# A change to a kernel

A Trainium2 kernel in raw Bass. Each change is traced through the code before it is run; then its result is given, and at the end why.

## The inputs

From the reference program:

~~~python
kernel_name = 'mk_hybrid_d1_jaxref_r8_098fc5'
~~~

The reference program's inputs, by name, type and shape:

~~~text
L0_attn_a_x: float32 [2, 1024, 128]
L0_attn_a_w_in: float32 [384, 128]
L0_attn_a_kernel_offsets: float32 [16, 16]
L0_attn_a_kernel_amplitudes: float32 [16, 16]
L0_attn_a_kernel_sharpness: float32 [16, 16]
L0_attn_b_W_in: float32 [128, 772]
L0_attn_b_conv_w: float32 [4, 512]
L0_attn_b_conv_b: float32 [512]
L0_attn_b_dt_bias: float32 [4]
L0_attn_b_A_log: float32 [4]
L0_attn_b_D: float32 [4]
L0_attn_b_norm_w: float32 [256]
L0_attn_b_W_out: float32 [256, 128]
L0_ffn_router_w: float32 [64, 128]
L0_ffn_correction_bias: float32 [64]
L0_ffn_up_w: float32 [64, 128, 64]
L0_ffn_down_w: float32 [64, 64, 128]
L0_ffn_shared_up_w: float32 [128, 256]
L0_ffn_shared_down_w: float32 [256, 128]
~~~

## The kernel

This version passes the check below. Parts that the changes do not touch are left out, as marked.

~~~python
import math
import struct
from contextlib import ExitStack
import concourse.bass as bass
from concourse import mybir
ALU = mybir.AluOpType
ACT = mybir.ActivationFunctionType
AX_X = mybir.AxisListType.X
F32 = mybir.dt.float32
BF16 = mybir.dt.bfloat16
F16 = mybir.dt.float16
F32R = mybir.dt.float32r
P = 128
D = 128
T = 2048
NT = T // P
BANK = 512
NQ = T // BANK
QT = BANK // P
LN_EPS = 1e-5
class Chain:
    def __init__(self, eng, sem, base=0):
        self.eng, self.sem, self.base, self.n = eng, sem, base, 0
# ... lines 24 to 27 left out
    def sync(self):
        self.eng.wait_ge(self.sem, self.base + self.n)
# ... lines 30 to 36 left out
    def sb(self, name, shape, dt=F32, ctx=None):
        return (ctx or self.ctx).enter_context(self.nc.sbuf_tensor(name, shape, dt))
# ... lines 39 to 50 left out
def allot_constants(m):
    m.ident = m.sb("ident", [P, P])
    m.identb = m.sb("identb", [P, P], BF16)
    m.flip_sum = m.sb("flip_sum", [P, 64], F16)
    m.pick = m.sb("pick", [P, 4, 9])
    m.upto = m.sb("upto", [P, P])
    m.after = m.sb("after", [P, P])
# ... lines 58 to 69 left out
def constants_turn(m, pool):
    nc = m.nc
    for t in (m.identb, m.flip_sum, m.pick):
# ... lines 73 to 76 left out
    pool_select(m, m.flip_sum[:], [[1, 64]], -63, ALU.not_equal, 1.0, 1).then_inc(m.turn_made, 1)
    pool.wait_ge(m.turn_made, 6)
    pool_select(m, m.flip_sum[:], [[1, 64]], -127, ALU.not_equal, 1.0, 1).then_inc(m.turn_made, 1)
# ... lines 80 to 86 left out
class LayerNorm:
    def __init__(self, m, tag, xn, xnT, bank):
        self.m, self.xn, self.xnT, self.bank = m, xn, xnT, bank
# ... lines 90 to 128 left out
    def tensor_quarter(self, pe, q):
# ... lines 130 to 132 left out
        for k in range(QT):
            last = self.m.nc.tensor.transpose(self.bank(q)[:, k * P:(k + 1) * P],
                                              self.xn[:, QT * q + k, :], self.m.ident[:])
        last.then_inc(self.turned, 1)
E_ALL = 64
# ... lines 138 to 149 left out
QH = NQ // HALVES
# ... lines 151 to 153 left out
HID_SLOTS = 4
# ... lines 155 to 164 left out
def weave(main, side):
    side = iter(side)
    due = next(side, None)
    for k, _ in enumerate(main):
        while due is not None and due <= k + 1:
            due = next(side, None)
    while due is not None:
# ... lines 172 to 196 left out
class Router:
# ... lines 198 to 201 left out
    def load(self, eng, router_w, correction_bias):
        eng.dma_start(self.rw[:], router_w).then_inc(self.rw_in, 16)
        eng.dma_start(self.cbias[:], correction_bias.rearrange("(a e) -> a e", a=1).broadcast_to([P, E_ALL])
                      ).then_inc(self.cbias_in, 16)
class FfnHead:
    def __init__(self, m, tag, b, tiles, router, xh, xl, c_rows, banks, plan, entry=None, spare=False):
# ... lines 208 to 211 left out
        self.before = None
# ... lines 213 to 220 left out
    def enter(self, eng, key):
        if key in self.entry:
            eng.wait_ge(*self.entry[key])
# ... lines 224 to 228 left out
    def tensor_program(self, pe):
        m, nc, t, at, router = self.m, self.m.nc, self.t, self.plan, self.router
        for j in range(QH):
            yield at.turn[j]
            pe.wait_ge(self.norm.norm, QT * (j + 1))
            self.enter(pe, "turn")
            for k in range(QT):
                last = nc.tensor.transpose(self.turn_bank[j][:, k * P:(k + 1) * P], t.xn[:, QT * j + k, :], m.ident[:])
            last.then_inc(self.turned, 1)
        for k in range(HT // 2):
            yield at.logits[k]
            if k == 0:
                pe.wait_ge(self.xnT_ready, QH)
                if self.before is None:
# ... lines 243 to 246 left out
            for tile in (2 * k, 2 * k + 1):
                last = nc.tensor.matmul(self.logit_bank[:, tile * E_ALL:(tile + 1) * E_ALL],
                                        t.xnT[:, tile * P:(tile + 1) * P], router.rwT[:], start=True, stop=True)
        last.then_inc(self.logits_ready, 1)
        yield at.newton + 8
        pe.wait_ge(self.rc_ready, 1)
        for k in range(QT):
            last = nc.tensor.transpose(self.c_bank[:, k * P:(k + 1) * P], t.rc[:, k, :, :].rearrange("p a e -> p (a e)"),
                                       m.ident[:])
        last.then_inc(self.rcT_done, 1)
    def scalar_program(self, a):
        nc, t, at = self.m.nc, self.t, self.plan
        yield at.var
        self.norm.scalar_root(a)
        yield at.score
# ... lines 262 to 270 left out
        yield at.root
        a.wait_ge(self.c_ready, 1)
        nc.scalar.activation(t.root, t.masked, ACT.Sqrt).then_inc(self.root_ready, 1)
    def pool_program(self, pool):
        if not self.spare:
            return
        nc, t, at = self.m.nc, self.t, self.plan
        for j in range(QH):
            yield at.turn[j]
            cols = slice(j * BANK, (j + 1) * BANK)
# ... lines 281 to 285 left out
    def vector_program(self, v):
        nc, t, at, router = self.m.nc, self.t, self.plan, self.router
        tt, ts = nc.vector.tensor_tensor, nc.vector.tensor_scalar
        yield at.var
        self.enter(v, "var")
        self.norm.vector_variance(v, 0)
        yield at.rows[0]
# ... lines 293 to 295 left out
        yield at.rows[1]
        self.norm.vector_rows(v, self.b * HT + QT, QT)
        for j in range(QH):
            cols = slice(j * BANK, (j + 1) * BANK)
            yield at.turn[j]
# ... lines 301 to 304 left out
            if not self.spare:
                yield at.turn[j] + 1
# ... lines 307 to 310 left out
        yield at.logits[0]
        if self.before is None:
# ... lines 313 to 316 left out
        place = at.route
        def more():
            nonlocal place
            place += at.every
# ... lines 321 to 323 left out
        if self.before is None:
# ... lines 325 to 386 left out
        place = at.newton
# ... lines 388 to 401 left out
        yield at.newton + 9
# ... lines 403 to 415 left out
def moe_ffn(m, tag, router_w, correction_bias, c_rows, first_done=False, out=None):
    nc = m.nc
    with ExitStack() as stage:
        m.stage = stage
        def sb(name, shape, dt=F32):
            return m.sb(f"{tag}_{name}", shape, dt, stage)
# ... lines 422 to 434 left out
        tiles = HeadTiles(sb, sb("xn", [P, HT, D])[:], sb("xnT", [D, TH])[:], [four[:, k, :, :] for k in range(4)])
# ... lines 436 to 464 left out
        def pe_units(pe):
            def up(unit):
                n, cols = unit.n, slice(unit.j * BANK, (unit.j + 1) * BANK)
# ... lines 468 to 471 left out
                for k, (w, x) in enumerate(((m.wu_h, xh[unit.b]), (m.wu_h, xl[unit.b]), (m.wu_l, xh[unit.b]))):
                    last = nc.tensor.matmul(hid[:, n % HID_SLOTS, :], w[:, unit.pp, :], x[:, cols],
                                            start=(k == 0), stop=(k == 2))
                last.then_inc(u.up_done, 1)
            def down(unit):
# ... lines 477 to 480 left out
                for k, (w, x) in enumerate(((m.wd_h, act_h), (m.wd_h, act_l), (m.wd_l, act_h))):
                    last = nc.tensor.matmul(acc[:, unit.j, :], w[:, unit.pp, :], x[:, s, :],
                                            start=(unit.pp == 0 and k == 0), stop=(unit.pp == NPAIRS - 1 and k == 2),
                                            skip_group_check=True)
                last.then_inc(u.down_done, 1)
# ... lines 486 to 493 left out
        def pe_tail(pe):
            for q in range(NQ):
                yield tail_place(q) + 4
                pe.wait_ge(u.outT_ready, q + 1)
                for k in range(QT):
                    last = nc.tensor.transpose(misc[:, q % QH, k * P:(k + 1) * P], outT[:, q % QH, k * P:(k + 1) * P],
                                               m.ident[:])
                last.then_inc(u.out_turned, 1)
# ... lines 502 to 530 left out
        def dve_units(v):
            for unit in map(Unit, range(ALL_UNITS)):
# ... lines 533 to 536 left out
                if k is None:
# ... lines 538 to 545 left out
        def dve_tail(v):
            for q in range(NQ):
# ... lines 548 to 551 left out
                if out is None:
# ... lines 553 to 555 left out
            if out is None:
                v.wait_ge(u.stats_taken, NT)
        def stage_program(head, units, tail, eng):
            def side():
                yield from head(heads[1], eng)
                yield from tail(eng)
            if heads[0]:
                run(head(heads[0], eng))
            weave(units(eng), side())
        with nc.Block() as block:
            @block.sync
            def _(sp):
# ... lines 568 to 574 left out
                if out is None:
# ... lines 576 to 591 left out
HD = D // HEADS
KERNELS = 16
BATCH = 2
L = T // BATCH
LT = L // P
G4 = 4
HEAD_GROUPS = HEADS // G4
ITERS = BATCH * HEAD_GROUPS
PIECES = 3
TERMS = ((0, 1), (0, 2), (0, 0), (1, 0), (2, 0), (1, 1))
QK_ROWS = len(TERMS) * HD
HALF = P // 2
MAX_W = 2 * L - P
COL_W = 2 * L - HALF
CHUNKS = 4
CW = COL_W // CHUNKS
STEPS = 2 * LT
ALL_STEPS = STEPS * ITERS
SLOTS = 3
OUT_COLS = G4 * (HD + 1)
# ... lines 612 to 615 left out
MAXIMA = G4 * LT // 2
# ... lines 617 to 621 left out
def step_columns(s, u):
    lh, mb = s // LT, LT - 1 - s % LT
    return lh * BANK - mb * P - u * HALF + L - HALF
class Pair:
    def __init__(self, n):
        self.n, self.phase, p = n, n // PHASE_PAIRS, n % PHASE_PAIRS
        self.it, self.lh = self.phase // 2, self.phase % 2
        self.b, self.g = self.it % BATCH, self.it // BATCH
        self.hp, self.lbq, self.mh = p // 8, p % 8 // 2, p % 2
        self.lb = self.lh * (LT // 2) + self.lbq
        self.last = p == PHASE_PAIRS - 1
def pairs_of_step(S):
    return [n for n in (AHEAD + 2 * S, AHEAD + 2 * S + 1) if n < PHASE_PAIRS * PHASES]
def phase_turned_in(S):
    return S // LT + 1 if S % LT == LT - 2 and S // LT + 1 < PHASES else None
def phase_out_in(S):
    return S // LT - 1 if S % LT == 2 and S >= LT else None
class Slots:
    def __init__(self):
# ... lines 641 to 645 left out
        for S in range(ALL_STEPS):
            pairs = pairs_of_step(S)
            if phase_out_in(S) is not None:
                self.take(("out", phase_out_in(S)), 1)
            for n in pairs[:1]:
                self.take(("pair", n), 2)
            if phase_turned_in(S) is not None:
                self.take(("maxima", phase_turned_in(S)), 1)
            for n in pairs[1:]:
# ... lines 655 to 657 left out
        self.out_bank = self.pairs_over % SLOTS
        self.others = [k for k in range(SLOTS) if k != self.out_bank]
# ... lines 660 to 663 left out
    def out(self, phase):
        at = self.start["out", phase]
        return (self.out_bank, at) if at >= self.pairs_over else (at % SLOTS, at + 1 - SLOTS)
class RowNorm:
    def __init__(self, m, tag, xn, t0, n, first=0):
        self.m, self.xn, self.tiles, self.first = m, xn, range(t0, t0 + n), first
        self.cut = slice(t0, t0 + n)
# ... lines 671 to 709 left out
def attention(m, x, w_in, offsets, amplitudes, sharpness, up_w, down_w, shared_up_w, shared_down_w,
              router_w, correction_bias, c_rows, early):
    nc = m.nc
    with ExitStack() as stage:
        before = ExitStack()
        m.stage = before
        def pre(name, shape, dt=F32):
            return m.sb(f"at_{name}", shape, dt, before)
        def sb(name, shape, dt=F32):
            return m.sb(f"at_{name}", shape, dt, stage)
        def sem(name):
            return m.sem(f"at_{name}")
        kd = nc.dram_tensor("k_parts", [HEADS, QK_ROWS, T], BF16).ap()
        qd = nc.dram_tensor("q_parts", [HEADS, QK_ROWS, T], BF16).ap()
        bias_d = nc.dram_tensor("bias_rows", [2, HEADS, 2 * L], F16).ap()
        bias_lo, bias_hi = (bias_d[k] for k in range(2))
        s1 = m.ps("at_rows", [P, SLOTS, BANK], ctx=stage)
        s2 = m.ps("at_cols", [P, 2, 2, BANK], ctx=stage)
        pv = m.ps("at_pv", [P, BANK], ctx=stage)
        xn, xnT = pre("xn", [P, NT, D]), pre("xnT", [D, T])
        wraw, wT = pre("wraw", [P, 3, D]), pre("wT", [D, 3, D])
        HG = HEADS * KERNELS // P
        off, amp, shp = pre("off", [P, HG]), pre("amp", [P, HG]), pre("shp", [P, HG])
        gau = pre("gau", [P, HG, 2 * L])
        ramp_i = gau[:, 0, :].bitcast(mybir.dt.int32)
        amp_mask, amp_of = pre("amp_mask", [P, HG, 2 * HEADS]), pre("amp_of", [P, HG, 2 * HEADS])
        b_hi, b_lo = pre("b_hi", [P, BANK], F16), pre("b_lo", [P, BANK], F16)
        parts = pre("parts", [P, BATCH, 2, PIECES, L], BF16)
        norms = [RowNorm(m, f"at{b}", xn, b * LT, LT) for b in range(BATCH)]
        before.close()
        allot_weights(m)
        m.x0 = [m.sb(f"x0_{k}", [D, TH], F32R, early) for k in ("high", "low")]
        m.stage = stage
        v_nat = sb("v_nat", [P, NT, D])
        q_st = sb("q_stack", [P, BATCH, 2, 2, BANK], BF16)
# ... lines 745 to 751 stand in the diff
        rest, whole = prob[:, 0, :, :], prob[:, 1, :, :]
        raw = sb("raw_weights", [P, 2, 2, WCOLS])
        mx = sb("maxima", [P, MAXIMA, 2])
        mtop = sb("mtop", [P, 3, MAXIMA])
        negm = sb("negm", [P, 2, PIECES, HP_MAXIMA], BF16)
        negT = sb("negT", [PIECES * MAXIMA, P], BF16)
        oT = sb("oT", [P, BANK])
        rden = sb("rden", [P, QT, G4])
        onorm = sb("onorm", [P, QT, G4, HD])
        w_loaded, small_loaded = sem("w_loaded"), sem("small_loaded")
        x_in = [sem(f"x_in{q}") for q in range(NQ)]
        turned, xnT_ready = sem("turned"), sem("xnT_ready")
        w_turned, w_ready = sem("w_turned"), sem("w_ready")
        ramp_made, square_ready, gauss_ready = sem("ramp_made"), sem("square_ready"), sem("gauss_ready")
        mask_made, amp_ready, signs = sem("mask_made"), sem("amp_ready"), sem("signs_ready")
        bias_ready, b_hi_ready, b_lo_ready = sem("bias_ready"), sem("b_hi_ready"), sem("b_lo_ready")
        b_hi_out, b_lo_out = sem("b_hi_out"), sem("b_lo_out")
        proj_done, proj_read = sem("proj_done"), sem("proj_read")
        whole_ready, rest_ready = sem("whole_ready"), sem("rest_ready")
        high_first, high_ready = sem("high_first"), sem("high_ready")
        mid_ready, low_ready = sem("mid_ready"), sem("low_ready")
        stored = [sem("parts_out0"), sem("parts_out1")]
        v_done, v_copied = sem("v_done"), sem("v_copied")
        ones_made, ones_in = sem("ones_made"), sem("ones_in")
        vst_preset, v_ready = sem("vst_preset"), sem("v_ready")
        rest_out = sem("parts_out_rest")
        stack_in = [sem("stack_in_even"), sem("stack_in_odd")]
        max_tab_in = [sem(f"max_tab_in{hp}") for hp in range(2)]
        tab_in = [sem(f"tab_in{c}") for c in range(CHUNKS)]
        fills, slots_free = sem("slots_filled"), sem("slots_free")
        m_order, negm_ready = sem("m_order"), sem("negm_ready")
        max_in = [sem("max_in_low"), sem("max_in_high")]
        cols_ready, exp_done, pv_done = sem("cols_ready"), sem("exp_done"), sem("pv_done")
        oT_ready, o_order, x_added = sem("oT_ready"), sem("o_order"), sem("x_added")
        stats_taken = sem("stats_taken")
        raw_in = [sem("raw_in_even"), sem("raw_in_odd")]
        raw_high, raw_low = sem("raw_high"), sem("raw_low")
        slots = Slots()
        router = Router(m, sb, "at")
        tiles = HeadTiles(sb, v_nat[:, 0:HT, :], v_nat[:, HT:NT, :].rearrange("p t d -> p (t d)"),
                          [raw[:, i, j, :].rearrange("p (t e) -> p t e", e=E_ALL) for i in range(2) for j in range(2)])
        free = [s1[:, k, :] for k in slots.others]
        entry = {"var": (stats_taken, LT), "rows": (v_ready, ITERS), "turn": (slots_free, slots.pairs_over),
                 "score": (raw_low, 2 * len(WEIGHT_STEPS))}
        head = FfnHead(m, "f1", 0, tiles, router, m.x0[0][:], m.x0[1][:], c_rows, (free, free[1], free[0]),
                       AMONG_STEPS, entry, spare=True)
        KINDS = 2 * NQ
        STORES = 2 * PIECES
        FIRST_STACK = 16 * 6
        MORE_STACK = 16 * 8
        def stack_count(g):
            return FIRST_STACK + MORE_STACK * g
        def proj_bank(n):
            return s2[:, n % 4 // 2, n % 2, :]
        def v_bank(g):
            return pv[:] if g == 0 else proj_bank(g - 1)
        def part(n, piece):
            q = n // 2
            return parts[:, q // 2, n % 2, piece, q % 2 * BANK:(q % 2 + 1) * BANK]
        def takes(s, c):
            return step_columns(s, 1) < (c + 1) * CW and step_columns(s, 0) + BANK > c * CW
        chunk_ends = [max(s for s in range(STEPS) if takes(s, c)) for c in range(CHUNKS)]
        chunk_starts = [min(s for s in range(STEPS) if takes(s, c)) for c in range(CHUNKS)]
        def store_piece(eng, b, kind, piece, cut, out):
            at = [r for r, term in enumerate(TERMS) if term[1 - kind] == piece]
            step = at[1] - at[0] if len(at) > 1 else 1
            rows = (kd, qd)[kind][:, :, b * L:(b + 1) * L].rearrange("h (d r) l -> (h d) r l", d=HD)
            src = parts[cut, b, kind, piece, :].unsqueeze(1).broadcast_to([cut.stop - cut.start, len(at), L])
            eng.dma_start(rows[cut, at[0]:at[-1] + 1:step, :], src).then_inc(out, 16)
# ... lines 821 to 836 stand in the diff
                eng.dma_start(q_st[HALF * j:HALF * j + QK_ROWS, b, lh, :, :],
                              qd[G4 * g + j:G4 * g + G4:2, :, c0:c0 + BANK].rearrange("h r l -> r h l")
                              ).then_inc(stack_in[b], 16)
        def send_maxima(eng, phase, halves=(0, 1)):
            eng.wait_ge(slots_free, slots.end["maxima", phase])
            b, lh = phase // 2 % 2, phase % 2
            for j in halves:
                r = HALF * j + QK_ROWS
                n = PIECES * HP_MAXIMA
                eng.dma_start(q_st[r:r + PIECES, b, lh, :, :].rearrange("p h (t l) -> p (h t) l", l=P),
                              negT[j * n:(j + 1) * n, :]).then_inc(max_in[lh], 16)
        def load_k(eng, g, b, c0, n):
            for j in range(2):
                eng.dma_start(k_st[HALF * j:HALF * j + QK_ROWS, b, :, c0:c0 + n],
                              kd[G4 * g + j:G4 * g + G4:2, :, b * L + c0:b * L + c0 + n].rearrange("h r l -> r h l")
                              ).then_inc(stack_in[b], 16)
        def load_weights(eng, k):
            up, down = raw[:, k % 2, 0, :], raw[:, k % 2, 1, :]
            if k == 0:
                eng.dma_start(up[:, 0:SHARED * P], shared_up_w).then_inc(raw_in[0], 16)
                eng.dma_start(down[:, 0:SHARED * P].rearrange("p (s d) -> p s d", s=SHARED),
                              shared_down_w.rearrange("(s p) d -> p s d", p=P)).then_inc(raw_in[0], 16)
                return
            e = 2 * WPAIRS * (k - 1)
            eng.dma_start(up.rearrange("p (e i) -> p e i", i=HID),
                          up_w[e:e + 2 * WPAIRS].rearrange("e d i -> d e i")).then_inc(raw_in[k % 2], 16)
            eng.dma_start(down.rearrange("p (n d) -> p n d", d=D),
                          down_w[e:e + 2 * WPAIRS].rearrange("(n a) i d -> (a i) n d", a=2)).then_inc(raw_in[k % 2], 16)
        def weight_cut(k):
            return slice(0, SHARED) if k == 0 else slice(SHARED + WPAIRS * (k - 1), SHARED + WPAIRS * k)
        with nc.Block() as block:
            @block.sync
            def _(sp):
                rows = x.rearrange("b (q t p) d -> (b q) p t d", p=P, t=QT)
                for q in range(NQ):
                    sp.dma_start(m.x[:, QT * q:QT * (q + 1), :], rows[q]).then_inc(x_in[q], 16)
                pieces = list(enumerate((high_ready, mid_ready, low_ready)))
                sp.wait_ge(high_first, 2)
                for piece, ready in pieces:
                    sp.wait_ge(ready, 4 if piece else 2)
                    for kind in range(2):
                        store_piece(sp, 0, kind, piece, slice(0, G4 * HD), stored[0])
                    if piece == 0:
                        sp.wait_ge(b_hi_ready, 1)
                        for c in range(2, 4):
                            store_bias(sp, bias_hi, b_hi, b_hi_out, c)
                sp.wait_ge(stored[0], 16 * STORES)
                load_k(sp, 0, 0, 0, L)
                for lh in range(2):
                    load_q(sp, 0, 0, lh)
                router.load(sp, router_w, correction_bias)
                sp.wait_ge(b_lo_ready, 1)
                for c in range(4):
                    store_bias(sp, bias_lo, b_lo, b_lo_out, c)
                for piece, _ in pieces:
                    for kind in range(2):
                        store_piece(sp, 0, kind, piece, slice(G4 * HD, P), rest_out)
                sp.wait_ge(ones_made, 1)
                for j in range(2):
                    r = HALF * j + QK_ROWS
                    sp.dma_start(k_st[r:r + PIECES].rearrange("p b h l -> p (b h l)").bitcast(F32)
                                 .rearrange("p (n c) -> p n c", c=P),
                                 two_ones[0:PIECES, :].unsqueeze(1).broadcast_to([PIECES, BATCH * L // P, P])
# ... lines 900 to 902 left out
                for c in range(CHUNKS):
                    load_table(sp, 0, c)
                for piece, ready in pieces:
                    sp.wait_ge(ready, 8 if piece else 6)
                    for kind in range(2):
                        store_piece(sp, 1, kind, piece, slice(0, P), stored[1])
                send_maxima(sp, 0, (1,))
                sp.wait_ge(stored[1], 16 * STORES)
                load_k(sp, 0, 1, 0, L)
                for lh in range(2):
                    load_q(sp, 0, 1, lh)
                sp.wait_ge(rest_out, 16 * STORES)
                for S in range(ALL_STEPS):
                    it, s = S // STEPS, S % STEPS
                    b, g = it % BATCH, it // BATCH
                    more = g + 1 < HEAD_GROUPS
                    if phase_turned_in(S) is not None:
                        send_maxima(sp, phase_turned_in(S))
# ... lines 921 to 925 left out
                    if more:
                        for p in map(Pair, pairs_of_step(S)):
                            if p.b == 1 and p.lh == 1 and p.lbq == LT // 2 - 1 and p.mh == 1:
                                sp.wait_ge(slots_free, slots.end["pair", p.n])
                                load_max_tables(sp, g + 1, p.hp)
                        if b == 1 and s in chunk_ends:
                            sp.wait_ge(cols_ready, 2 * (S + 1))
                            for c in range(CHUNKS):
                                if chunk_ends[c] == s:
                                    load_table(sp, g + 1, c)
                        if s in (LT - 1, LT + 3, STEPS - 1):
                            sp.wait_ge(cols_ready, 2 * (S + 1))
# ... lines 938 to 945 left out
            def pool_program(pool):
                tt = nc.gpsimd.tensor_tensor
                nc.gpsimd.iota(ramp_i, [[1, 2 * L]], base=1 - L, channel_multiplier=0).then_inc(ramp_made, 1)
# ... lines 949 to 973 left out
                def take_v(it):
                    b, c0 = it % BATCH, it // BATCH * G4 * HD
                    nc.gpsimd.tensor_copy(
                        vst[:, b, :, :, 0:HD],
                        v_nat[:, b * LT:(b + 1) * LT, c0:c0 + G4 * HD].rearrange("p t (h d) -> p t h d", h=G4)
# ... lines 979 to 981 left out
                for it in range(BATCH):
                    take_v(it)
                constants_rest(m, pool)
                def split_weights(k):
# ... lines 986 to 991 left out
                    for a, (high, low) in enumerate(((m.wu_h, m.wu_l), (m.wd_h, m.wd_l))):
# ... lines 993 to 996 left out
                for S in range(ALL_STEPS):
                    if S % STEPS == 0 and S >= STEPS and S // STEPS + 1 < ITERS:
                        pool.wait_ge(pv_done, S)
                        take_v(S // STEPS + 1)
# ... lines 1001 to 1003 left out
            def tensor_program(pe):
                mm = nc.tensor.matmul
                pe.wait_ge(w_loaded, 16)
                pe.wait_ge(m.ident_made, 1)
                for a in range(3):
                    last = nc.tensor.transpose(pv[:, a * P:(a + 1) * P], wraw[:, a, :], m.ident[:])
                last.then_inc(w_turned, 1)
                def turn_rows(q):
                    pe.wait_ge(norms[q // 2].norm, QT * (q % 2 + 1))
                    for k in range(QT):
                        last = nc.tensor.transpose(s1[:, q % 2, k * P:(k + 1) * P], xn[:, QT * q + k, :], m.ident[:])
                    last.then_inc(turned, 1)
                def project(n):
                    pe.wait_ge(xnT_ready, n // 2 + 1)
                    mm(proj_bank(n), wT[:, (0, 2)[n % 2], :], xnT[:, n // 2 * BANK:(n // 2 + 1) * BANK],
                       start=True, stop=True).then_inc(proj_done, 1)
                turn_rows(0)
                turn_rows(1)
                pe.wait_ge(w_ready, 2)
                for n in range(KINDS // 2):
                    project(n)
                pe.wait_ge(amp_ready, 1)
                pe.wait_ge(gauss_ready, HG)
                for g in range(HG):
                    for c in range(4):
                        last = mm(s1[32 * c:32 * (c + 1), 2, :], amp_of[:, g, :], gau[:, g, c * BANK:(c + 1) * BANK],
                                  start=(g == 0), stop=(g == HG - 1))
                last.then_inc(bias_ready, 1)
                turn_rows(2)
                turn_rows(3)
                def second_batch():
                    for n in range(KINDS // 2, KINDS):
                        pe.wait_ge(proj_read, n - 3)
                        project(n)
                    yield
                    for g in range(NQ):
                        if g:
                            pe.wait_ge(high_ready, KINDS // 2 - 2 + g)
                        for k in range(QT):
                            t = g * QT + k
                            last = mm(v_bank(g)[:, k * P:(k + 1) * P], xnT[:, t * P:(t + 1) * P], wT[:, 1, :],
                                      start=True, stop=True)
                            if k % 2 == 1:
                                if k == QT - 1:
                                    last.then_inc(v_done, 1)
                                yield
                def rows_pair(n):
                    p, at = Pair(n), slots.start["pair", n]
                    if n % (2 * PHASE_PAIRS) == 0:
                        pe.wait_ge(stack_in[p.b], stack_count(p.g))
                    for j in range(2):
# ... lines 1055 to 1062 stand in the diff
                    pe.wait_ge(slots_free, at + 1 - SLOTS)
                    slot = s1[:, at % SLOTS, :].bitcast(BF16)
                    nc.tensor.transpose(slot[0:PIECES * MAXIMA, 0:P], negm[:].rearrange("p j a n -> p (j a n)"),
                                        m.identb[:]).then_inc(fills, 1)
                def turn_outputs(phase):
                    bank, freed = slots.out(phase)
                    pe.wait_ge(oT_ready, phase + 1)
                    pe.wait_ge(slots_free, freed)
                    for t in range(QT):
                        last = mm(s1[:, bank, t * OUT_COLS:(t + 1) * OUT_COLS], oT[:, t * P:(t + 1) * P],
                                  m.pick[:].rearrange("p h e -> p (h e)"), start=True, stop=True)
                    last.then_inc(fills, 1)
                def scores(S, hp):
                    it, s = S // STEPS, S % STEPS
                    b, lh, mb = it % BATCH, s // LT, LT - 1 - s % LT
                    if S > 0:
# ... lines 1079 to 1092 stand in the diff
                    pe.wait_ge(exp_done, 2 * S + 2)
                    if s == 0:
                        pe.wait_ge(v_ready, it + 1)
                    if s % LT == 0 and S > 0:
                        pe.wait_ge(oT_ready, S // LT)
                    for h in range(G4):
                        last = mm(pv[32 * h:32 * h + 32, :], vst[:, it % 2, LT - 1 - s % LT, h, :], prob[:, S % 2, h, :],
                                  start=(s % LT == 0), stop=(s % LT == LT - 1))
                    last.then_inc(pv_done, 1)
                pe.wait_ge(xnT_ready, NQ)
                pe.wait_ge(b_lo_ready, 1)
                more = second_batch()
                next(more)
                for n in range(AHEAD):
                    rows_pair(n)
                    if n:
                        next(more, None)
                    if n + 1 == TURN_FIRST_AFTER:
                        pe.wait_ge(m.turn_made, TURN_MADE)
                        turn_maxima(0)
                for _ in more:
                    pass
                pe.wait_ge(v_copied, NQ)
                pe.wait_ge(high_ready, KINDS - 2)
                pe.wait_ge(ones_in, 32)
                for S in range(ALL_STEPS):
                    it, s = S // STEPS, S % STEPS
                    pairs = pairs_of_step(S)
                    if phase_out_in(S) is not None:
                        turn_outputs(phase_out_in(S))
                    for n in pairs[:1]:
# ... lines 1124 to 1148 stand in the diff
                products(ALL_STEPS - 1)
                turn_outputs(PHASES - 1)
            def scalar_program(a):
                act = nc.scalar.activation
                for t, src in ((off, offsets), (shp, sharpness), (amp, amplitudes)):
                    a.dma_start(t[:], src.rearrange("(g h) k -> (h k) g", g=HG),
                                allow_slow_non_contiguous=True).then_inc(small_loaded, 16)
                a.dma_start(wraw[:], w_in.rearrange("(a e) d -> e a d", a=3)).then_inc(w_loaded, 16)
                def square(g):
                    act(gau[:, g, :], ramp[:], ACT.Square, bias=off[:, g:g + 1]).then_inc(square_ready, 1)
                def gaussian(g):
                    a.wait_ge(square_ready, g + 1)
                    act(gau[:, g, :], gau[:, g, :], ACT.Exp, scale=shp[:, g:g + 1]).then_inc(gauss_ready, 1)
                def high_part(n):
                    a.wait_ge(proj_done, n + 1)
                    nc.scalar.copy(part(n, 0), proj_bank(n)).then_inc(high_ready, 1)
                norms[0].scalar_root(a)
                a.wait_ge(signs, 3)
                square(0)
                a.wait_ge(w_turned, 1)
                nc.scalar.copy(wT[:, 0:2, :].rearrange("p a d -> p (a d)"), pv[:, 0:2 * D]).then_inc(w_ready, 1)
                nc.scalar.mul(wT[:, 2, :], pv[:, 2 * D:3 * D], 1.0 / math.sqrt(HD)).then_inc(w_ready, 1)
                square(1)
                for g in range(HG):
                    gaussian(g)
                    high_part(2 + g)
                a.wait_ge(bias_ready, 1)
                nc.scalar.copy(b_hi[:], s1[:, 2, :]).then_inc(b_hi_ready, 1)
                a.wait_ge(b_hi_ready, 1)
                for c in range(2):
                    store_bias(a, bias_hi, b_hi, b_hi_out, c)
                norms[1].scalar_root(a)
                a.wait_ge(b_hi_out, 64)
                for hp in range(2):
                    load_max_tables(a, 0, hp)
# ... lines 1184 to 1193 left out
                def take_outputs(phase):
                    a.wait_ge(pv_done, LT * (phase + 1))
                    if phase:
                        a.wait_ge(fills, slots.end["out", phase - 1])
                    nc.scalar.copy(oT[:], pv[:]).then_inc(oT_ready, 1)
                for S in range(ALL_STEPS):
                    if S % LT == 1 and S > 1:
                        take_outputs(S // LT - 1)
                    for hp in range(2):
                        a.wait_ge(cols_ready, 2 * S + hp + 1)
                        if S >= 2:
                            a.wait_ge(pv_done, S - 1)
                        act(prob[:, S % 2, 2 * hp:2 * hp + 2, :], s2[:, hp, :, :], ACT.Exp).then_inc(exp_done, 1)
                    yield
                take_outputs(PHASES - 1)
            def vector_program(v):
# ... lines 1210 to 1220 left out
                def rows_turned(q):
                    v.wait_ge(turned, q + 1)
                    nc.vector.tensor_copy(xnT[:, q * BANK:(q + 1) * BANK], s1[:, q % 2, :]).then_inc(xnT_ready, 1)
# ... lines 1224 to 1241 left out
                tt(b_lo[:], s1[:, 2, :], b_hi[:], ALU.subtract).then_inc(b_lo_ready, 1)
# ... lines 1243 to 1248 left out
                def pair_maxima(n):
                    p, at = Pair(n), slots.start["pair", n]
                    if p.b == 0 and p.lh == 0 and p.lbq == 0 and p.mh == 0:
                        v.wait_ge(max_tab_in[p.hp], 32 * (p.g + 1))
                    c = p.lb * P - p.mh * BANK + L - BANK
                    for j in range(2):
                        slot = s1[:, (at + j) % SLOTS, :]
                        v.wait_ge(fills, at + j + 1)
                        nc.vector.tensor_tensor_reduce(
                            out=slot, in0=slot, in1=t_max[:, 2 * p.hp + j, c:c + BANK][:, ::-1], scale=1.0,
                            scalar=-3.0e38, op0=ALU.add, op1=ALU.max,
                            accum_out=mx[:, j * HP_MAXIMA + p.hp * LT // 2 + p.lbq, p.mh:p.mh + 1]).then_inc(slots_free, 1)
                    if p.last:
                        negate_maxima(p.phase, slots.end["pair", n])
                def negate_maxima(phase, freed):
                    v.wait_ge(slots_free, freed)
                    def piece(k):
# ... lines 1266 to 1269 left out
                    ch.link(ts(piece(0), top(0), -1.0, None, ALU.mult))
                    ch.link(stt(out=top(1), in0=top(0), scalar=-1.0, in1=piece(0), op0=ALU.mult, op1=ALU.subtract))
                    ch.link(nc.vector.tensor_copy(piece(1), top(1)))
                    ch.link(tt(top(2), top(1), piece(1), ALU.subtract))
                    nc.vector.tensor_copy(piece(2), top(2)).then_inc(negm_ready, 1)
                def copy_maxima(phase):
                    v.wait_ge(fills, slots.end["maxima", phase])
                    if phase:
                        v.wait_ge(max_in[(phase - 1) % 2], 32 * ((phase - 1) // 2 + 1))
                    slot = s1[:, slots.start["maxima", phase] % SLOTS, :].bitcast(BF16)
                    nc.vector.tensor_copy(negT[:], slot[0:PIECES * MAXIMA, 0:P]).then_inc(slots_free, 1)
                def add_outputs(phase):
                    it, lh = phase // 2, phase % 2
                    c0, t0 = it // BATCH * G4 * HD, it % BATCH * LT + lh * QT
                    t4 = s1[:, slots.out(phase)[0], 0:QT * OUT_COLS].rearrange("p (t h e) -> p t h e", t=QT, h=G4)
                    v.wait_ge(fills, slots.end["out", phase])
# ... lines 1286 to 1289 left out
                    tt(onorm[:], t4[:, :, :, 0:HD], rden[:].unsqueeze(3).broadcast_to([P, QT, G4, HD]),
                       ALU.mult).then_inc(slots_free, 1)
                    v.wait_ge(slots_free, slots.end["out", phase])
                    rows = m.x[:, t0:t0 + QT, c0:c0 + G4 * HD]
                    tt(rows, rows, onorm[:].rearrange("p t h e -> p t (h e)"), ALU.add).then_inc(x_added, 1)
                    if it >= ITERS - BATCH:
# ... lines 1296 to 1302 left out
                for S in range(ALL_STEPS):
                    pairs = pairs_of_step(S)
                    if phase_out_in(S) is not None:
                        add_outputs(phase_out_in(S))
                    for n in pairs[:1]:
                        pair_maxima(n)
                    if phase_turned_in(S) is not None:
                        copy_maxima(phase_turned_in(S))
                    for n in pairs[1:]:
# ... lines 1312 to 1329 left out
SH = 4
# ... lines 1331 to 1338 left out
def mamba(m, W_in, conv_w, conv_b, dt_bias, A_log, Dskip, norm_w, W_out):
    nc = m.nc
    with ExitStack() as stage:
        m.stage = stage
        def sb(name, shape, dt=F32):
            return m.sb(f"ss_{name}", shape, dt, stage)
# ... lines 1345 to 1378 left out
        cols_turned, cols_ready = sem("cols_turned"), sem("cols_ready")
# ... lines 1380 to 1402 left out
        with nc.Block() as block:
# ... lines 1404 to 1417 left out
            def _(pe):
                mm = nc.tensor.matmul
# ... lines 1420 to 1426 left out
                for n in range(NU):
# ... lines 1428 to 1432 left out
                    mm(ps[:, 2 + n % 2, :], wx[:, blk, :], xnT[:, q * BANK:(q + 1) * BANK],
# ... lines 1434 to 1436 left out
                    mm(ps[:, 4 + n % 2, 0:ZD], xnT[:, n * P:(n + 1) * P], wzd[:],
                       start=True, stop=True).then_inc(zd_done, 1)
                pe.wait_ge(dec_ready, 1)
                for k, mask in enumerate((m.upto, m.after, m.ones)):
                    last = mm(ps[:, 6, k * NT * SH:(k + 1) * NT * SH], mask[:],
                              dec[:].rearrange("p t h -> p (t h)"), start=True, stop=True)
                last.then_inc(sums_done, 1)
                pe.wait_ge(expo_ready, 1)
                with pe.Fori(0, SEQ_CHUNKS) as i:
                    for b in range(SEQS):
# ... lines 1447 to 1449 left out
                        for k in range(3):
                            last = nc.tensor.transpose(ps[:, pb + 1, k * P:(k + 1) * P], xch[:, b, k, :], m.ident[:])
                        last.then_inc(tok_done, 1)
                        pe.wait_ge(H_ready, n + (b + 1))
                        mm(ps[:, pb + 2, 0:P], xch[:, b, 2, :], xch[:, b, 3, :], start=True, stop=True).then_inc(gt_done, 1)
                        pe.wait_ge(R_ready, n + (b + 1))
                        mm(ps[:, pb, :], m.after[:], R[:, b, :, :].rearrange("p h i -> p (h i)"),
                           start=True, stop=True).then_inc(seg_done, 1)
                    for b in range(SEQS):
# ... lines 1459 to 1461 left out
                        mm(ps[:, pb + 2, P:P + INNER], xch[:, b, 3, :], H[:, b, :, :].rearrange("p h c -> p (h c)"),
# ... lines 1463 to 1465 left out
                        for h in range(SH):
                            a = h // 2
                            last = mm(ps[:, pb + 3, h * P:(h + 1) * P], M[:, b, h, :],
                                      dtx[:, b, 2 * a:2 * a + 2, :].rearrange("p h c -> p (h c)"), start=True, stop=True)
                        last.then_inc(intra_done, 1)
                        pe.wait_ge(wxx_ready, n + (b + 1))
                        pe.wait_ge(btok_ready, n + (b + 1))
                        mm(ps[:, pb, 0:INNER], btok[:, b, :], wxx[:, b, :, :].rearrange("p h c -> p (h c)"),
# ... lines 1474 to 1477 left out
                for g in range(NT // 2 + 1):
                    if g < NT // 2:
                        if g >= 2:
                            pe.wait_ge(yT_ready, g - 1)
                        for j in range(2):
                            for c in range(2):
                                last = nc.tensor.transpose(ps[:, g % 2, (2 * j + c) * P:(2 * j + c + 1) * P],
                                                           yg[:, 2 * g + j, c * P:(c + 1) * P], m.ident[:])
                        last.then_inc(yT_done, 1)
                    if g >= 1:
# ... lines 1488 to 1491 left out
                        for j in range(2):
                            for c in range(2):
                                last = mm(ps[:, 2 + f % 2, j * P:(j + 1) * P], ygT[:, f % 2, j, c, :], wout[:, c, :],
                                          start=(c == 0), stop=(c == 1))
                        last.then_inc(out_done, 1)
            @block.scalar
            def _(a):
# ... lines 1499 to 1503 left out
                nc.scalar.copy(cols[:], ps[:, 7, 0:NV]).then_inc(cols_ready, 1)
                for q in range(2, NQ):
                    ln.scalar_quarter(a, q)
                a.wait_ge(cols_ready, 1)
                a.wait_ge(padded, 1)
                for n in range(NU):
                    q, blk = n // CB, n % CB
                    s, c0 = q // 2, (q % 2) * BANK
                    a.wait_ge(conv_done, n + 1)
                    act(xc[:, blk, s, c0:c0 + BANK], ps[:, 2 + n % 2, :], ACT.Identity,
                        bias=cbias[:, blk:blk + 1], scale=tap[:, CONV - 1, blk:blk + 1]).then_inc(raw_ready, 1)
                    if s:
                        a.wait_ge(conv_ready, n - 2 * CB + 1 if c0 else CB * (SEQ // BANK - 1) + blk + 1)
                    nc.scalar.copy(raw[:, blk, CONV - 1 + c0:CONV - 1 + c0 + BANK],
# ... lines 1518 to 1528 left out
                for n in range(NU):
                    q, blk = n // CB, n % CB
                    s, c0 = q // 2, (q % 2) * BANK
                    a.wait_ge(conv_ready, n + 1)
                    act(xc[:, blk, s, c0:c0 + BANK], xc[:, blk, s, c0:c0 + BANK], ACT.Silu).then_inc(silu_ready, 1)
# ... lines 1534 to 1538 left out
                def square(i, b):
                    n = SEQS * i
                    t = bass.ds(i + b * SEQ_CHUNKS, 1)
# ... lines 1542 to 1545 left out
                def body(i, first=False, final=False):
# ... lines 1547 to 1550 left out
                    for b in range(SEQS):
                        if not final:
                            a.wait_ge(inter_done, n + (b + 1))
                            nc.scalar.copy(xch[:, b, :, :], xc[:, :, b, bass.ds(P * i + P, P)]).then_inc(chunk_ready, 1)
# ... lines 1555 to 1573 left out
            def _(pool):
# ... lines 1575 to 1617 left out
                for b in range(SEQS):
                    make_R(b, slice(b * SEQ_CHUNKS, b * SEQ_CHUNKS + 1))
                def body(i, more):
                    n = SEQS * i
                    for b in range(SEQS):
                        t = bass.ds(i + b * SEQ_CHUNKS, 1)
# ... lines 1624 to 1627 left out
                        if more:
                            pool.wait_ge(seg_done, n + (b + 1))
                            make_R(b, bass.ds(i + (b * SEQ_CHUNKS + 1), 1))
                    for b in range(SEQS):
                        t = bass.ds(i + b * SEQ_CHUNKS, 1)
# ... lines 1633 to 1643 left out
            def _(v):
# ... lines 1645 to 1647 left out
                v.wait_ge(cols_ready, 1)
                for n in range(NU):
                    q, blk = n // CB, n % CB
                    s, c0 = q // 2, (q % 2) * BANK
                    v.wait_ge(raw_ready, n + 1)
                    v.wait_ge(conv_read, n + 1)
                    out = xc[:, blk, s, c0:c0 + BANK]
                    for k in range(CONV - 1):
                        ins = stt(out=out, in0=raw[:, blk, c0 + k:c0 + k + BANK], scalar=tap[:, k, blk:blk + 1],
# ... lines 1657 to 1670 left out
                with v.Fori(0, SEQ_CHUNKS) as i:
# ... lines 1672 to 1674 left out
                    for b in range(SEQS):
                        t = bass.ds(i + b * SEQ_CHUNKS, 1)
# ... lines 1677 to 1694 left out
                    for b in range(SEQS):
                        t = bass.ds(i + b * SEQ_CHUNKS, 1)
# ... lines 1697 to 1752 left out
def kernel(**inputs):
# ... lines 1754 to 1763 left out
    for i, (shape, dtype) in enumerate(_OUTS):
# ... lines 1765 to 1769 left out
~~~

## The check

Each version is built for the chip and then run in the instruction-level simulator with its race detector on. The run must end, and the outputs must be finite and agree with the reference within bounds. A version can fail by a data race, a semaphore race, a deadlock, NaN or inf, wrong values, a read of memory that it has not written, or a refusal by the build. The simulator fills memory that was never written with NaN and refuses most reads of bytes that still belong to an earlier tile.

## Change 1, to the kernel above

~~~diff
--- before.py
+++ after.py
@@ -745,7 +745,7 @@
         k_st = sb("k_stack", [P, BATCH, 2, L], BF16)
         vst = sb("v_stack", [P, BATCH, LT, G4, 32])
         two_ones, warm = sb("two_ones", [32, P]), sb("warm", [P, 1])
-        t_col = sb("table_cols", [P, G4, COL_W], F16)
+        t_col = sb("table_cols", [P, 2, G4 // 2, COL_W], F16)
         t_max = sb("table_max", [P, G4, MAX_W], F16)
         prob = sb("prob", [P, 2, G4, BANK])
         ramp = t_max[:].rearrange("p h n -> p (h n)")[:, 0:4 * L].bitcast(F32)
@@ -821,16 +821,17 @@
         def store_bias(eng, to, b_rows, out, c):
             eng.dma_start(to[:, c * BANK:(c + 1) * BANK], b_rows[32 * c:32 * c + HEADS, :]).then_inc(out, 16)
         def toeplitz(row, h0, nh, parts, c0, n):
-            a = row[h0:h0 + nh, c0:c0 + n]
-            return bass.AP(tensor=a.tensor, offset=a.offset, ap=[[1, parts], [2 * L, nh], [1, n]])
+            a = row[h0:h0 + 1, c0:c0 + n]
+            return bass.AP(tensor=a.tensor, offset=a.offset, ap=[[1, parts], [2 * 2 * L, nh], [1, n]])
         def load_max_tables(eng, g, hp):
             for h in (2 * hp, 2 * hp + 1):
                 eng.dma_start(t_max[:, h:h + 1, :],
                               toeplitz(bias_hi, G4 * g + h, 1, P, 0, MAX_W)).then_inc(max_tab_in[hp], 16)
         def load_table(eng, g, c):
-            for r, row in ((0, bias_hi), (HALF, bias_lo)):
-                eng.dma_start(t_col[r:r + HALF, :, c * CW:(c + 1) * CW],
-                              toeplitz(row, G4 * g, G4, HALF, c * CW, CW)).then_inc(tab_in[c], 16)
+            for j in range(2):
+                for piece, row in enumerate((bias_hi, bias_lo)):
+                    eng.dma_start(t_col[HALF * j:HALF * (j + 1), piece, :, c * CW:(c + 1) * CW],
+                                  toeplitz(row, G4 * g + j, G4 // 2, HALF, c * CW, CW)).then_inc(tab_in[c], 16)
         def load_q(eng, g, b, lh):
             for j in range(2):
                 c0 = b * L + lh * BANK
@@ -1055,8 +1056,12 @@
                         r = slice(HALF * j, HALF * j + QK_ROWS)
                         if at + j >= SLOTS:
                             pe.wait_ge(slots_free, at + j + 1 - SLOTS)
-                        mm(s1[:, (at + j) % SLOTS, :], q_st[r, p.b, p.lh, p.hp, p.lbq * P:(p.lbq + 1) * P],
-                           k_st[r, p.b, p.hp, p.mh * BANK:(p.mh + 1) * BANK], start=True, stop=True).then_inc(fills, 1)
+                        for c in range(2):
+                            q0 = p.lbq * P + c * HALF
+                            last = mm(s1[c * HALF:(c + 1) * HALF, (at + j) % SLOTS, :],
+                                      q_st[r, p.b, p.lh, p.hp, q0:q0 + HALF],
+                                      k_st[r, p.b, p.hp, p.mh * BANK:(p.mh + 1) * BANK], start=True, stop=True)
+                        last.then_inc(fills, 1)
                 def turn_maxima(phase):
                     at = slots.start["maxima", phase]
                     pe.wait_ge(negm_ready, phase + 1)
@@ -1079,14 +1084,18 @@
                         pe.wait_ge(exp_done, 2 * (S - 1) + hp + 1)
                     for j in range(2):
                         r = slice(HALF * j, HALF * j + QK_ROWS + PIECES)
-                        mm(s2[:, hp, j, :], k_st[r, b, hp, mb * P:(mb + 1) * P],
-                           q_st[r, b, lh, hp, :], start=True, stop=False)
+                        for u in range(2):
+                            k0 = mb * P + u * HALF
+                            mm(s2[u * HALF:(u + 1) * HALF, hp, j, :], k_st[r, b, hp, k0:k0 + HALF],
+                               q_st[r, b, lh, hp, :], start=True, stop=False)
                 def biases(S, hp):
-                    for j in range(2):
-                        for u in range(2):
-                            c = step_columns(S % STEPS, u)
-                            last = mm(s2[u * HALF:(u + 1) * HALF, hp, j, :], m.flip_sum[:],
-                                      t_col[:, 2 * hp + j, c:c + BANK], start=False, stop=True)
+                    for piece in range(2):
+                        for j in range(2):
+                            half = slice(HALF * j, HALF * (j + 1))
+                            for u in range(2):
+                                c = step_columns(S % STEPS, u)
+                                last = mm(s2[u * HALF:(u + 1) * HALF, hp, j, :], m.flip_sum[half, :],
+                                          t_col[half, piece, hp, c:c + BANK], start=False, stop=piece == 1)
                     last.then_inc(cols_ready, 1)
                 def products(S):
                     it, s = S // STEPS, S % STEPS
@@ -1124,25 +1133,18 @@
                         rows_pair(n)
                     if s % LT == 0:
                         pe.wait_ge(max_in[s // LT], 32 * (it + 1))
-                    if pairs:
-                        for hp in range(2):
-                            scores(S, hp)
-                        if phase_turned_in(S) is not None:
-                            turn_maxima(phase_turned_in(S))
-                        if it % BATCH == 0:
-                            for c in range(CHUNKS):
-                                if chunk_starts[c] == s:
-                                    pe.wait_ge(tab_in[c], 32 * (it // BATCH + 1))
-                        for hp in range(2):
-                            biases(S, hp)
-                        for n in pairs[1:]:
-                            rows_pair(n)
-                    else:
-                        for hp in range(2):
-                            scores(S, hp)
-                            biases(S, hp)
-                            if hp == 0 and phase_turned_in(S) is not None:
-                                turn_maxima(phase_turned_in(S))
+                    if it % BATCH == 0:
+                        for c in range(CHUNKS):
+                            if chunk_starts[c] == s:
+                                pe.wait_ge(tab_in[c], 64 * (it // BATCH + 1))
+                    scores(S, 0)
+                    biases(S, 0)
+                    scores(S, 1)
+                    if phase_turned_in(S) is not None:
+                        turn_maxima(phase_turned_in(S))
+                    for n in pairs[1:]:
+                        rows_pair(n)
+                    biases(S, 1)
                     if S > 0:
                         products(S - 1)
                     yield
~~~

### Trace

1. The hunks, in order.
- `t_col` changes from [P, 4, COL_W] to [P, 2, 2, COL_W] F16, the same bytes.
- `toeplitz`: the base is one head row; the head step goes from `2 * L` to `2 * 2 * L`.
- `load_table`: four DMAs per chunk instead of two, each +16 on `tab_in[c]`. Partition half j now holds head parity j; dim 1 holds hi or lo.
- `rows_pair`: each matmul into an `s1` slot splits into two of 64 output partitions; `fills` rises on the last.
- `scores`: the same split into `s2[u*64:(u+1)*64, hp, j]`.
- `biases`: one K=128 matmul per (j, u) becomes two K=64 matmuls, with `flip_sum[half]` and `t_col[half, piece, hp]`.
- Step loop: the `tab_in` wait goes from 32 to 64 per group and moves up. The order becomes scores 0, biases 0, scores 1, turn_maxima, second pair, biases 1.

2. Table addressing. With L = 1024, a head row of `bias_d` is 2048 elements and the new step is 4096, two heads. Does head `G4*g + j + 2*i` match the reader? `load_k` takes `kd[G4*g + j : G4*g + G4 : 2]`, so half j, index hp is head 4g + 2hp + j. The old reader took `t_col[:, 2*hp + j]`, the same head, and the new one takes `t_col[half j, piece, hp]` with i = hp. They agree. Bounds: COL_W = 1984, CW = 496; for c = 3 the highest element in a row is 1488 + 63 + 495 = 2046, under 2048. The highest head is 4g + 1 + 2, inside the group. `load_max_tables` passes nh = 1, so the step is never taken there.

3. `tab_in` counts. Four DMAs of 16 give 64 per chunk per group: the wait is 64 at it = 0 and 128 at it = 2. Can group g+1's increments fill group g's wait? The reload stands behind `sp.wait_ge(cols_ready, 2 * (S + 1))` at b = 1, and TensorE passed the wait at b = 0 before raising those counts. The wait was formerly under `if pairs`; now unconditional, it fires only at `it % BATCH == 0` on chunks already issued by then. At it = 2, s = 0, c runs 0 to 575, chunks 0 and 1, reloaded during it = 1. No cycle arises.

4. Values of the bias. `flip_sum` is filled at base −63 and −127 with channel multiplier 1: a one where p + i = 63 in partitions 0–63, and where p + i = 127 in partitions 64–127. Each half is therefore the same 64×64 flip, and `flip_sum[half]` starts on the same partition as `t_col[half]`, 0 or 64. The sum hi + lo, formerly over K = 128, now forms in PSUM over two matmuls. All four (half, piece) blocks are written by `load_table` before the wait of step 3.

5. Written-bits. `scores` issues `start=True` on partitions 0–63 and then 64–127 of one bank. Does the second clear the first? The Trainium skill, PSUM — Partial Sum Buffer, states that the clear covers the bank only on the quadrants the matmul writes; u = 0 writes quadrants 0–1 and u = 1 quadrants 2–3. The bias matmuls then add, piece 0 without stop and piece 1 with it. The `s1` halves in `rows_pair` behave alike, and `fills` still rises once per slot. The Trainium skill, TensorE: Matmul & The Clock Gate, states that matmuls start and end in program order, so the increment on `last` covers both halves.

6. Row tiles in one bank. QK_ROWS = 6·HD must fit with 3 more rows in 64; OUT_COLS = 36 with `pick` [P, 4, 9] gives HD = 8, so 48 and 51 rows. The PSUM page warns that two TensorE writes from different row tiles of one tiling mode into one bank and quadrant collide unless software orders them. Banks at step S: `s2[:, hp, j]` is written by scores and biases from rows 64j only, so each of the four `s2` banks sees one row tile throughout. Inside `biases` j = 0 and j = 1 run on different row tiles, but into different banks. That suspicion closes for `s2`.

7. The `s1` slots. A pair takes slots at and at+1 mod 3, with row tiles 0 and 64, so a slot changes row tile between uses: slot 0 takes j = 0 of one pair and j = 1 of the next. The line `pe.wait_ge(slots_free, at + j + 1 - SLOTS)` holds the new write until VectorE has released the slot, which followed `fills` of the earlier matmul. Both halves c = 0, 1 stand after that wait and share one row tile. Before the loop, slots 0–2 are first written with no such wait, exactly where the old single matmuls stood, behind `xnT_ready` at NQ and `b_lo_ready`; the first writes touch the same bytes.

8. The new order against ScalarE. `scores(S, hp)` waits `exp_done >= 2*(S-1) + hp + 1`. S = 1: 1 for hp 0, 2 for hp 1. `biases(S, 0)` raises `cols_ready` to 2S+1, `biases(S, 1)` to 2S+2, in the same order as before. ScalarE reads `s2[:, 0]` after 2S+1 while TensorE writes `s2[:, 1]` and `s1`, other banks. Exp of (S, 0) also needs `pv_done >= S-1`, raised by `products(S-2)` at the end of step S−1, already issued. `products(S-1)` needs `exp_done >= 2S`, whose `cols_ready` came in step S−1.

9. The new order against VectorE and the sync queue. The sequence first pair, `turn_maxima`, second pair is unchanged and matches `Slots` and the vector loop. The second pair now precedes `biases(S, 1)`, so `cols_ready = 2S+2` depends on `slots_free`. Can the release depend on that count? The second pair needs slots freed by `pair_maxima` of the first pair or by VectorE's work before it. `pair_maxima` may wait on `max_tab_in`, loaded by the sync queue after `slots_free` of a pair of an earlier step; sync's earlier waits include `cols_ready` of earlier steps. `copy_maxima(phase)` at S = 8·phase − 2 waits `max_in` of phase−1, sent at S − 8. Within step S the sync queue's `cols_ready` waits come after `send_maxima` and the table loads. `send_maxima` waits on `copy_maxima`, which needs that `max_in` and `turn_maxima`, issued before the second pair. Sync lines 921–925 and 938–945 and the vector lines after 1312 are left out.

10. The branch without pairs. Formerly `turn_maxima` came after `biases(S, 0)`; now it comes after `scores(S, 1)` as well. That adds the wait `exp_done >= 2S`, met from step S−1. Its transpose writes an `s1` slot while the `s2[:, 1]` groups are open; it clears bits in its own bank only. The woven head program writes `s1` banks from `slots.others` at the `yield`, after all `s2` groups have stopped.

11. Operand legality. Stationary operands are now [48 or 51, 64] bf16 and [64, 64] fp16, starting at partition 0 or 64; outputs start at 0 or 64 with 512 fp32 columns, one bank. Row and column positions follow the operands' start partitions. The passing code already has 64-partition outputs in `biases`, and the new combination of 64 rows with 64 columns is a tile position at multiples of 32. SBUF and PSUM totals are unchanged.

12. Weighing. No fault follows from the printed lines: indices, counts and flags agree. The riskiest new access is the bias matmul from row tile 64 next to one from row tile 0; it is closed by `s2[u * HALF:(u + 1) * HALF, hp, j, :]` taking the same j as `half`, so each bank keeps one row tile. What remains is a possible bank-conflict report or a build check on split accumulation groups, neither shown by the code. The version is expected to pass.

Verdict before the run: it passes the check (chance of passing: 77 in 100).

### Result

The version passed the check. It also gave the right result on a Trainium2 chip.

## Why change 1 passed

A near version failed with a data race:

~~~text
PsumBankConflict: PSUM bank conflict (core 0): PE WRITE(at_cols) and the earlier PE WRITE(at_cols) both use PSUM bank 4, partitions 0-31, and nothing orders them: the earlier instruction is PE instruction #151 and engine PE is only synchronized with PE instructions through #138. PSUM collision: two Tensor Engine matmuls from different row tiles (stationary operands at SBUF partitions 64 and 0, tiling mode 64x64) write the same PSUM bank quadrant (partitions 0-63 and 0-63) without ordering. The PE array runs different row tiles of one tiling mode concurrently; on trn2 this is NRT error 1004 (PSUM_COLLISION) at 4 or more fp32 columns per matmul and silently wrong sums at 1-2 columns.
[cut]
~~~

From that version to this one (the hunks that bear on the fault; one other is left out):

~~~diff
--- before.py
+++ after.py
@@ -746,5 +746,5 @@
         vst = sb("v_stack", [P, BATCH, LT, G4, 32])
         two_ones, warm = sb("two_ones", [32, P]), sb("warm", [P, 1])
-        t_col = sb("table_cols", [P, G4, COL_W], F16)
+        t_col = sb("table_cols", [P, 2, G4 // 2, COL_W], F16)
         t_max = sb("table_max", [P, G4, MAX_W], F16)
         prob = sb("prob", [P, 2, G4, BANK])
@@ -829,7 +829,8 @@
                               toeplitz(bias_hi, G4 * g + h, 1, P, 0, MAX_W)).then_inc(max_tab_in[hp], 16)
         def load_table(eng, g, c):
-            for r, row in ((0, bias_hi), (HALF, bias_lo)):
-                eng.dma_start(t_col[r:r + HALF, :, c * CW:(c + 1) * CW],
-                              toeplitz(row, G4 * g, G4, HALF, c * CW, CW)).then_inc(tab_in[c], 16)
+            for j in range(2):
+                for piece, row in enumerate((bias_hi, bias_lo)):
+                    eng.dma_start(t_col[HALF * j:HALF * (j + 1), piece, :, c * CW:(c + 1) * CW],
+                                  toeplitz(row, G4 * g + j, G4 // 2, HALF, c * CW, CW)).then_inc(tab_in[c], 16)
         def load_q(eng, g, b, lh):
             for j in range(2):
@@ -1088,14 +1089,13 @@
                             mm(s2[u * HALF:(u + 1) * HALF, hp, j, :], k_st[r, b, hp, k0:k0 + HALF],
                                q_st[r, b, lh, hp, :], start=True, stop=False)
-                def biases(S, hp, second):
-                    for r in range(2):
-                        j = 1 - r if second else r
-                        half = slice(HALF * r, HALF * (r + 1))
-                        for u in range(2):
-                            c = step_columns(S % STEPS, u)
-                            last = mm(s2[u * HALF:(u + 1) * HALF, hp, j, :], m.flip_sum[half, :],
-                                      t_col[half, 2 * hp + j, c:c + BANK], start=False, stop=second)
-                    if second:
-                        last.then_inc(cols_ready, 1)
+                def biases(S, hp):
+                    for piece in range(2):
+                        for j in range(2):
+                            half = slice(HALF * j, HALF * (j + 1))
+                            for u in range(2):
+                                c = step_columns(S % STEPS, u)
+                                last = mm(s2[u * HALF:(u + 1) * HALF, hp, j, :], m.flip_sum[half, :],
+                                          t_col[half, piece, hp, c:c + BANK], start=False, stop=piece == 1)
+                    last.then_inc(cols_ready, 1)
                 def products(S):
                     it, s = S // STEPS, S % STEPS
@@ -1137,19 +1137,13 @@
                         for c in range(CHUNKS):
                             if chunk_starts[c] == s:
-                                pe.wait_ge(tab_in[c], 32 * (it // BATCH + 1))
+                                pe.wait_ge(tab_in[c], 64 * (it // BATCH + 1))
                     scores(S, 0)
-                    biases(S, 0, False)
+                    biases(S, 0)
                     scores(S, 1)
                     if phase_turned_in(S) is not None:
                         turn_maxima(phase_turned_in(S))
-                    if pairs:
-                        biases(S, 0, True)
-                        biases(S, 1, False)
-                        for n in pairs[1:]:
-                            rows_pair(n)
-                    else:
-                        biases(S, 1, False)
-                        biases(S, 0, True)
-                    biases(S, 1, True)
+                    for n in pairs[1:]:
+                        rows_pair(n)
+                    biases(S, 1)
                     if S > 0:
                         products(S - 1)
~~~

The risk lay in `biases`, whose matmuls now contract over 64 rows and, like the split `scores`, write 64 partitions. The Trainium skill, PSUM — Partial Sum Buffer, states that TensorE writes from different row tiles of one tiling mode into one bank and quadrant collide unless software orders them; the message agrees.

Here `half = slice(HALF * j, HALF * (j + 1))` and `s2[u * HALF:(u + 1) * HALF, hp, j, :]` share j, as `scores` does, so each `s2` bank keeps one row tile. The new `load_table` allows this: half j holds head parity j, with hi and lo along `piece`.

The near version kept hi in partitions 0–63 and lo in 64–127, so every bank needed both halves. With `j = 1 - r if second else r`, `biases(S, 0, True)` wrote bank (0, 0) from row tile 64 and bank (0, 1) from row tile 0, after first-pass writes from the other tile, with no semaphore on those writes. The message names `at_cols`, bank 4, stationary partitions 64 and 0, mode 64x64; only this second pass changes an `at_cols` bank's row tile inside a step, so it is one side, and the first pass or `scores` is the other. The original kernel had both halves in one matmul over all 128 rows, so its bias matmuls had no second row tile.

The trace in hindsight. The forecast was right. Step 6 decided it: "each of the four `s2` banks sees one row tile throughout" holds for the step loop, and step 12 named the shared j as the closing line. Step 6 inferred HD = 8 from `pick`; step 7 rested on `Slots` lines left out; step 9 rested partly on sync and vector lines left out, as it said. Its claim that the `cols_ready` waits come after "the table loads" holds for `load_max_tables` only: `load_table(sp, g + 1, c)` stands behind `sp.wait_ge(cols_ready, 2 * (S + 1))`, which closes no cycle, since TensorE waits for those chunks only in the next group. The result settles the doubts of step 12: no bank-conflict report and no build refusal of split accumulation groups. The chip run gave right values.

To carry over. When a 128-row matmul is split into 64-row matmuls that accumulate in one PSUM bank, list per bank and quadrant the stationary operand's start partition of every writer. Writers of one tiling mode must share it, or a wait or an explicit drain must order them.
